# A change to a kernel

A Trainium2 kernel in raw Bass. Each change is traced through the code before it is run; then its result is given, and at the end why.

## The inputs

From the reference program:

~~~python
kernel_name = 'mk_adj_preln_d1_adj_r2_5b83a6'
_drawn_inputs = setup_inputs
def setup_inputs(seed: int=0):
    np.random.seed(seed)
    _w = jnp.asarray
    def _rec_inputs():
        import jax
        import jax.numpy as jnp
        _gk = jax.random.key(seed)
        x = 0.0001732 + 1 * jax.random.normal(jax.random.fold_in(_gk, 1), (5120, 64), jnp.float32)
        _a = jax.random.bernoulli(jax.random.fold_in(_gk, 2), 0.000390625, (5120, 5120))
        _af = _a.astype(jnp.float32)
        _af = _af * jax.random.uniform(jax.random.fold_in(_gk, 3), (5120, 5120), jnp.float32, 0.05, 0.02)
        adj = _af
        return (x, adj)
    x, adj = _rec_inputs()
    def _L0_gnn_setup():
        import jax, jax.numpy as jnp
        import numpy as np
        N_USERS = 2048
        N_ITEMS = 3072
        EMB = 64
        LN_EPS = 1e-05
        key = jax.random.key(seed)
        ks = jax.random.split(key, 10)
        N = N_USERS + N_ITEMS
        ego = jax.random.normal(ks[0], (N, EMB), jnp.float32)
        adj = (jax.random.uniform(ks[1], (N, N), jnp.float32) < 0.01).astype(jnp.float32) * 0.02
        xav = float(np.sqrt(6.0 / (EMB + EMB)))
        W_u = jax.random.uniform(ks[2], (EMB, EMB), jnp.float32, -xav, xav)
        W_i = jax.random.uniform(ks[3], (EMB, EMB), jnp.float32, -xav, xav)
        diag_u = jax.random.uniform(ks[4], (N_USERS,), jnp.float32, 0.99, 1.01)
        diag_i = jax.random.uniform(ks[5], (N_ITEMS,), jnp.float32, 0.99, 1.01)
        par_u = jax.random.uniform(ks[6], (2,), jnp.float32, 0.0, 0.99)
        par_i = jax.random.uniform(ks[7], (2,), jnp.float32, 0.0, 0.99)
        ln_gamma = jnp.ones((EMB,), jnp.float32)
        ln_beta = jnp.zeros((EMB,), jnp.float32)
        return {'ego_embeddings': ego, 'adj': adj, 'W_u': W_u, 'diag_u': diag_u, 'par_u': par_u, 'W_i': W_i, 'diag_i': diag_i, 'par_i': par_i, 'ln_gamma': ln_gamma, 'ln_beta': ln_beta}
    _L0_gnn_all = _L0_gnn_setup()
    _L0_gnn_in = {k: v for k, v in _L0_gnn_all.items() if k in ('W_u', 'diag_u', 'par_u', 'W_i', 'diag_i', 'par_i', 'ln_gamma', 'ln_beta')}
    del _L0_gnn_all
    return {'x': x, 'adj': adj, 'L0_gnn_W_u': _L0_gnn_in['W_u'], 'L0_gnn_diag_u': _L0_gnn_in['diag_u'], 'L0_gnn_par_u': _L0_gnn_in['par_u'], 'L0_gnn_W_i': _L0_gnn_in['W_i'], 'L0_gnn_diag_i': _L0_gnn_in['diag_i'], 'L0_gnn_par_i': _L0_gnn_in['par_i'], 'L0_gnn_ln_gamma': _L0_gnn_in['ln_gamma'], 'L0_gnn_ln_beta': _L0_gnn_in['ln_beta']}
def setup_inputs(seed=0):
    import zlib
    import numpy as np
    out = dict(_drawn_inputs(seed))
    spreads = {'L0_gnn_ln_gamma': (1.0, 0.2), 'L0_gnn_ln_beta': (0.0, 0.1)}
    factors = {'L0_gnn_diag_u': 8.0, 'L0_gnn_W_i': 4.257, 'L0_gnn_diag_i': 8.0}
    for name, (base, spread) in spreads.items():
        noise = np.random.default_rng([zlib.crc32(name.encode()), seed]).standard_normal(out[name].shape)
        drawn = base * np.exp(spread * noise) if base else spread * noise
        out[name] = jnp.asarray(drawn.astype(out[name].dtype))
    for name, factor in factors.items():
        out[name] = (out[name] * factor).astype(out[name].dtype)
    return out
~~~

## The kernel

This version passes the check below.

~~~python
import numpy as np
import concourse.bass as bass
from concourse import mybir
from contextlib import ExitStack
FP32 = mybir.dt.float32
ALU = mybir.AluOpType
ACT = mybir.ActivationFunctionType
AX = mybir.AxisListType
P = 128
N = 5120
D = 64
USERS = 2048
EPS = 1e-5
TILES = N // P
USER_TILES = USERS // P
ITEM_TILES = TILES - USER_TILES
CHUNK = 8
CHUNKS = TILES // CHUNK
W = 256
KB = W // P
STRIPS = N // W
PAIRS = STRIPS // 2
HALF = CHUNK // 2 * P
TURN = 16
Q = 32
QUADS = P // Q
PE_CHUNK = 0
BATCH = 2
BATCHES = (CHUNKS - 1) // BATCH
BATCH_COLS = BATCH * CHUNK * P
COPIES = [(u, a) for a in range(QUADS) for u in range(QUADS)]
POOL_COPIES, ACT_COPIES, DVE_COPIES = COPIES[0:2], COPIES[2:9], COPIES[9:16]
GROUP = 512 // P
GROUPS = CHUNK * KB // GROUP
USES = 1 + GROUPS
assert USES % 2 == 1
def gnn_kernel(nc, x, adj, w_u, diag_u, par_u, w_i, diag_i, par_i, gamma, beta, out, resid_dram):
    def rows_of(t, c):
        lo, hi = c * CHUNK, (c + 1) * CHUNK
        if hi <= USER_TILES:
            return t[0:USERS, :].rearrange("(p r) m -> p r m", r=USER_TILES)[:, lo:hi, :]
        lo, hi = lo - USER_TILES, hi - USER_TILES
        return t[USERS:N, :].rearrange("(p r) m -> p r m", r=ITEM_TILES)[:, lo:hi, :]
    adj_rows = [rows_of(adj, c) for c in range(CHUNKS)]
    x_rows = [rows_of(x, c) for c in range(CHUNKS)]
    out_rows = [rows_of(out, c) for c in range(CHUNKS)]
    resid_rows = [rows_of(resid_dram, c) for c in range(CHUNKS)]
    ctx = ExitStack()
    with ctx:
        def sb(name, shape):
            return ctx.enter_context(nc.sbuf_tensor(name, shape, FP32))
        def sem(name):
            return ctx.enter_context(nc.semaphore(name))
        a_in = sb("a_in", [P, 2 * CHUNKS, CHUNK, W])
        at_pe = sb("at_pe", [P, 2, KB, CHUNK * P])
        at_batch = sb("at_batch", [P, 2, BATCHES, KB, BATCH_COLS])
        moved = sb("moved", [P, BATCHES, KB * BATCH_COLS])
        e_sb = sb("e_sb", [P, TILES, D])
        tT_sb = sb("tT_sb", [P, W])
        t_sb = sb("t_sb", [P, KB, D])
        ident = sb("ident", [P, P])
        fold = sb("fold", [P, D])
        center = sb("center", [P, P])
        gamma_sb = sb("gamma_sb", [P, D])
        eps_sb = sb("eps_sb", [P, 1])
        zero_sb = sb("zero_sb", [P, 1])
        first = at_batch[:, 1, :, :, :].rearrange("p g k n -> p (g k n)")
        first_e = e_sb[:, :, :].rearrange("p r d -> p (r d)")
        last_ = a_in[:, 0:CHUNKS, :, :].rearrange("p s r m -> p (s r m)")
        def cut(base, at, *shape):
            n = int(np.prod(shape))
            v = base[:, at:at + n]
            if len(shape) == 2:
                v = v.rearrange("p (a b) -> p a b", b=shape[1])
            return v
        at = 0
        resid = cut(first, at, TILES, D); at += TILES * D
        h_sb = cut(first, at, TILES, D); at += TILES * D
        hT_sb = cut(first, at, 2, 512); at += 2 * 512
        sq0 = cut(first_e, 0, CHUNKS, 512)
        w2_u = cut(first, at, P); at += P
        w2_i = cut(first, at, P); at += P
        diag_sb = cut(first, at, TILES); at += TILES
        par_sb = cut(first, at, 4); at += 4
        par2_sb = cut(first, at, 2); at += 2
        beta_sb = cut(first, at, D); at += D
        sum0 = cut(first, at, TILES); at += TILES
        var0 = cut(first, at, TILES); at += TILES
        std0 = cut(first, at, TILES); at += TILES
        assert at <= BATCHES * KB * BATCH_COLS
        at = 0
        yT = cut(last_, at, CHUNKS, 512); at += CHUNKS * 512
        sq1 = cut(moved[:, 0, :], 0, CHUNKS, 512)
        y_sb = cut(last_, at, TILES, D); at += TILES * D
        var1 = cut(last_, at, CHUNKS, CHUNK); at += TILES
        std1 = cut(last_, at, CHUNKS, CHUNK); at += TILES
        resid1 = cut(last_, at, TILES, D); at += TILES * D
        assert at <= CHUNKS * CHUNK * W
        acc = ctx.enter_context(nc.psum_tensor("acc", [P, CHUNKS, 512], FP32))
        t_ps = ctx.enter_context(nc.psum_tensor("t_ps", [P, 512], FP32))
        turn = ctx.enter_context(nc.psum_tensor("turn", [P, 2, 512], FP32))
        x_landed = [sem(f"x_landed{c}") for c in range(CHUNKS)]
        small_landed = sem("small_landed")
        a_landed = [sem(f"a_landed{s}") for s in range(2 * CHUNKS)]
        consts_made = sem("consts_made")
        w2_zeroed = sem("w2_zeroed")
        pool_order = sem("pool_order")
        dve_order = sem("dve_order")
        act_order = sem("act_order")
        centered0 = sem("centered0")
        squared0 = sem("squared0")
        var0_made = sem("var0_made")
        std0_made = sem("std0_made")
        h_made = sem("h_made")
        h_transposed = sem("h_transposed")
        hT_copied = sem("hT_copied")
        hw_made = sem("hw_made")
        e_made = sem("e_made")
        resid_made = sem("resid_made")
        resid_parked = sem("resid_parked")
        resid_landed = [sem(f"resid_landed{c}") for c in range(CHUNKS)]
        projected = [[sem(f"projected{b}_{c}") for c in range(CHUNKS)] for b in range(2)]
        batch_moved = [[sem(f"batch_moved{b}_{g}") for g in range(BATCHES)] for b in range(2)]
        transposed = [[sem(f"transposed{b}_{g}") for g in range(BATCHES)] for b in range(2)]
        tT_copied = sem("tT_copied")
        turn_filled = sem("turn_filled")
        turn_emptied = sem("turn_emptied")
        applied = [sem(f"applied{b}") for b in range(2)]
        acc_final = sem("acc_final")
        yT_copied = sem("yT_copied")
        y_centered = sem("y_centered")
        squared1 = sem("squared1")
        var1_made = sem("var1_made")
        std1_made = sem("std1_made")
        y_scaled = sem("y_scaled")
        y_made = sem("y_made")
        out_stored = sem("out_stored")
        def quadrant_copy(b, g, u, a):
            slot = b * CHUNKS + 1 + g * BATCH
            src = a_in[u * Q:(u + 1) * Q, slot:slot + BATCH, :, :].rearrange(
                "p c r (k g i) -> p k (c r) g i", k=KB, g=QUADS)
            dst = moved[a * Q:(a + 1) * Q, g, :].rearrange("p (k r g i) -> p k r g i", k=KB, g=QUADS, i=Q)
            return dst[:, :, :, u, :], src[:, :, :, a, :]
        def wait_batch(engine, i, b, g, peeled):
            if not (peeled and b == 0):
                engine.wait_ge(transposed[1 - b][g], (i + b) * TURN)
            for c in range(1 + g * BATCH, 1 + (g + 1) * BATCH):
                engine.wait_ge(a_landed[b * CHUNKS + c], (i + 1) * TURN)
        with nc.Block() as block:
            @block.sync
            def _(sp):
                for c in range(CHUNKS):
                    sp.dma_start(resid[:, c * CHUNK:(c + 1) * CHUNK, :], x_rows[c]).then_inc(x_landed[c], 16)
                def load(b, c, column):
                    slot = b * CHUNKS + c
                    sp.dma_start(a_in[:, slot, :, :], adj_rows[c][:, :, bass.ds(column, W)])\
                        .then_inc(a_landed[slot], 16)
                for b in range(2):
                    for c in range(CHUNKS):
                        load(b, c, b * W)
                for c in range(CHUNKS):
                    sp.wait_ge(resid_made, c + 1)
                    sp.dma_start(resid_rows[c], resid[:, c * CHUNK:(c + 1) * CHUNK, :]).then_inc(resid_parked, 16)
                with sp.Fori(1, PAIRS) as i:
                    for b in range(2):
                        for c in range(CHUNKS):
                            if c != PE_CHUNK:
                                sp.wait_ge(batch_moved[b][(c - 1) // BATCH], i * TURN)
                            sp.wait_ge(projected[b][c], i * TURN)
                            load(b, c, (i * 2 + b) * W)
                sp.wait_ge(acc_final, 1)
                for c in range(CHUNKS):
                    sp.dma_start(resid1[:, c * CHUNK:(c + 1) * CHUNK, :], resid_rows[c]).then_inc(resid_landed[c], 16)
                for c in range(CHUNKS):
                    sp.wait_ge(y_made, c + 1)
                    sp.dma_start(out_rows[c], y_sb[:, c * CHUNK:(c + 1) * CHUNK, :]).then_inc(out_stored, 16)
                sp.wait_ge(out_stored, 16 * CHUNKS)
            @block.gpsimd
            def _(pool):
                g = nc.gpsimd
                g.memset(ident[:, :], 0.0).then_inc(pool_order, 1)
                g.memset(fold[:, :], 0.0).then_inc(pool_order, 1)
                g.memset(center[:, :], 0.0).then_inc(pool_order, 1)
                g.memset(w2_u, 0.0).then_inc(w2_zeroed, 1)
                g.memset(w2_i, 0.0).then_inc(w2_zeroed, 1)
                g.memset(eps_sb[:, :], EPS).then_inc(consts_made, 1)
                g.memset(zero_sb[:, :], 0.0).then_inc(pool_order, 1)
                pool.wait_ge(pool_order, 4)
                g.memset(center[0:D, 0:D], -1.0 / D).then_inc(pool_order, 1)
                g.memset(center[D:P, D:P], -1.0 / D).then_inc(pool_order, 1)
                pool.wait_ge(pool_order, 6)
                g.affine_select(out=ident[:, :], in_=ident[:, :], compare_op=ALU.not_equal, fill=1.0,
                                base=0, pattern=[[-1, P]], channel_multiplier=1).then_inc(consts_made, 1)
                g.affine_select(out=fold[:, :], in_=fold[:, :], compare_op=ALU.not_equal, fill=1.0,
                                base=0, pattern=[[-1, D]], channel_multiplier=1).then_inc(pool_order, 1)
                pool.wait_ge(pool_order, 7)
                g.affine_select(out=fold[:, :], in_=fold[:, :], compare_op=ALU.not_equal, fill=1.0,
                                base=-D, pattern=[[-1, D]], channel_multiplier=1).then_inc(consts_made, 1)
                g.affine_select(out=center[:, :], in_=center[:, :], compare_op=ALU.not_equal, fill=1.0 - 1.0 / D,
                                base=0, pattern=[[-1, P]], channel_multiplier=1).then_inc(consts_made, 1)
                def move_pair(i, peeled):
                    for b in range(2):
                        for g in range(BATCHES):
                            wait_batch(pool, i, b, g, peeled)
                            for n, (u, a) in enumerate(POOL_COPIES):
                                dst, src = quadrant_copy(b, g, u, a)
                                if n == 0:
                                    zero = zero_sb[u * Q:(u + 1) * Q, :].unsqueeze(2).unsqueeze(3).to_broadcast(
                                        [Q, KB, BATCH * CHUNK, Q])
                                    nc.gpsimd.tensor_tensor(dst, src, zero, ALU.subtract)\
                                        .then_inc(batch_moved[b][g], 1)
                                else:
                                    nc.gpsimd.tensor_copy(dst, src).then_inc(batch_moved[b][g], 1)
                for c in range(CHUNKS):
                    r = resid[:, c * CHUNK:(c + 1) * CHUNK, :]
                    pool.wait_ge(h_made, c + 1)
                    nc.gpsimd.tensor_tensor(r, r, h_sb[:, c * CHUNK:(c + 1) * CHUNK, :], ALU.add).then_inc(pool_order, 1)
                pool.wait_ge(small_landed, 16 * 10)
                for c in range(CHUNKS):
                    r = resid[:, c * CHUNK:(c + 1) * CHUNK, :]
                    pool.wait_ge(pool_order, 8 + c)
                    nc.gpsimd.tensor_tensor(r, r, beta_sb.unsqueeze(1).to_broadcast([P, CHUNK, D]), ALU.add)\
                        .then_inc(resid_made, 1)
                pool.wait_ge(consts_made, 4)
                pool.wait_ge(resid_made, CHUNKS)
                move_pair(0, True)
                with pool.Fori(1, PAIRS) as i:
                    move_pair(i, False)
                for g in range(BATCHES):
                    pool.wait_ge(batch_moved[1][g], PAIRS * TURN)
                for c in range(CHUNKS):
                    y = y_sb[:, c * CHUNK:(c + 1) * CHUNK, :]
                    pool.wait_ge(resid_landed[c], 16)
                    pool.wait_ge(y_scaled, c + 1)
                    nc.gpsimd.tensor_tensor(y, y, resid1[:, c * CHUNK:(c + 1) * CHUNK, :], ALU.add).then_inc(y_made, 1)
            @block.scalar
            def _(act):
                s = nc.scalar
                act.dma_start(diag_sb[:, 0:USER_TILES], diag_u.rearrange("(p r) -> p r", p=P)).then_inc(small_landed, 16)
                act.dma_start(diag_sb[:, USER_TILES:TILES], diag_i.rearrange("(p r) -> p r", p=P)).then_inc(small_landed, 16)
                act.dma_start(par_sb[:, 0:2], par_u.unsqueeze(0).to_broadcast([P, 2])).then_inc(small_landed, 16)
                act.dma_start(par_sb[:, 2:4], par_i.unsqueeze(0).to_broadcast([P, 2])).then_inc(small_landed, 16)
                act.dma_start(gamma_sb[:, :], gamma.unsqueeze(0).to_broadcast([P, D])).then_inc(small_landed, 16)
                act.dma_start(beta_sb, beta.unsqueeze(0).to_broadcast([P, D])).then_inc(small_landed, 16)
                act.wait_ge(w2_zeroed, 2)
                act.dma_start(w2_u[0:D, 0:D], w_u).then_inc(small_landed, 16)
                act.dma_start(w2_u[D:P, D:P], w_u).then_inc(small_landed, 16)
                act.dma_start(w2_i[0:D, 0:D], w_i).then_inc(small_landed, 16)
                act.dma_start(w2_i[D:P, D:P], w_i).then_inc(small_landed, 16)
                act.wait_ge(consts_made, 4)
                for c in range(CHUNKS):
                    act.wait_ge(centered0, c + 1)
                    s.activation(sq0[:, c, :], h_sb[:, c * CHUNK:(c + 1) * CHUNK, :].rearrange("p r d -> p (r d)"),
                                 ACT.Square).then_inc(squared0, 1)
                for c in range(CHUNKS):
                    act.wait_ge(var0_made, c + 1)
                    s.activation(std0[:, c * CHUNK:(c + 1) * CHUNK], var0[:, c * CHUNK:(c + 1) * CHUNK],
                                 ACT.Sqrt, scale=1.0 / D, bias=eps_sb[:, 0:1]).then_inc(std0_made, 1)
                for c in range(CHUNKS):
                    act.wait_ge(h_transposed, c + 1)
                    if c >= 2:
                        act.wait_ge(hw_made, c - 1)
                    s.copy(hT_sb[:, c % 2, :], turn[:, 0, :]).then_inc(hT_copied, 1)
                def take_t(st):
                    act.wait_ge(turn_filled, st * USES)
                    s.copy(t_sb[:, :, :].rearrange("p k d -> p (k d)"), turn[:, 0, 0:KB * D]).then_inc(turn_emptied, 1)
                def pair(i, peeled):
                    for b in range(2):
                        st = i * 2 + b
                        if not (peeled and b == 0):
                            take_t(st)
                        for n in range(GROUPS):
                            act.wait_ge(turn_filled, st * USES + 1 + n)
                            s.copy(at_pe[:, b, :, :].rearrange("p k n -> p (k n)")[:, n * 512:(n + 1) * 512],
                                   turn[:, (1 + n) % 2, :]).then_inc(turn_emptied, 1)
                        for g in range(BATCHES):
                            wait_batch(act, i, b, g, peeled)
                            for u, a in ACT_COPIES:
                                dst, src = quadrant_copy(b, g, u, a)
                                s.copy(dst, src).then_inc(batch_moved[b][g], 1)
                pair(0, True)
                with act.Fori(1, PAIRS) as i:
                    pair(i, False)
                take_t(STRIPS)
                def copy_yT(c):
                    act.wait_ge(acc_final, c + 1)
                    s.copy(yT[:, c, :], acc[:, c, :]).then_inc(yT_copied, 1)
                copy_yT(0)
                copy_yT(1)
                for c in range(CHUNKS):
                    act.wait_ge(y_centered, c + 1)
                    s.activation(sq1[:, c, :], acc[:, c, :], ACT.Square).then_inc(squared1, 1)
                    if c + 2 < CHUNKS:
                        copy_yT(c + 2)
                    act.wait_ge(var1_made, c + 1)
                    s.activation(std1[:, c, :], var1[:, c, :], ACT.Sqrt, scale=1.0 / D,
                                 bias=eps_sb[:, 0:1]).then_inc(std1_made, 1)
            @block.vector
            def _(dve):
                v = nc.vector
                done = [0]
                def ordered(ins):
                    done[0] += 1
                    ins.then_inc(dve_order, 1)
                    dve.wait_ge(dve_order, done[0])
                def tiles(t, c):
                    return t[:, c * CHUNK:(c + 1) * CHUNK, :]
                def per_tile(t, c):
                    return t[:, c * CHUNK:(c + 1) * CHUNK].unsqueeze(2).to_broadcast([P, CHUNK, D])
                for c in range(CHUNKS):
                    dve.wait_ge(x_landed[c], 16)
                    sums = sum0[:, c * CHUNK:(c + 1) * CHUNK]
                    ordered(v.reduce_sum(sums, tiles(resid, c), AX.X))
                    ordered(v.tensor_scalar(sums, sums, 1.0 / D, None, ALU.mult))
                    v.tensor_tensor(tiles(h_sb, c), tiles(resid, c), per_tile(sum0, c), ALU.subtract)\
                        .then_inc(centered0, 1)
                for c in range(CHUNKS):
                    dve.wait_ge(squared0, c + 1)
                    v.reduce_sum(var0[:, c * CHUNK:(c + 1) * CHUNK],
                                 sq0[:, c, :].rearrange("p (r d) -> p r d", d=D), AX.X).then_inc(var0_made, 1)
                dve.wait_ge(small_landed, 16 * 10)
                for j, (lo, hi) in enumerate(((0, USER_TILES), (USER_TILES, TILES))):
                    ordered(v.tensor_tensor(par2_sb[:, j:j + 1], par_sb[:, 2 * j:2 * j + 1],
                                            par_sb[:, 2 * j + 1:2 * j + 2], ALU.mult))
                    ordered(v.tensor_scalar(diag_sb[:, lo:hi], diag_sb[:, lo:hi], par2_sb[:, j:j + 1], None, ALU.mult))
                for c in range(CHUNKS):
                    dve.wait_ge(std0_made, c + 1)
                    r = std0[:, c * CHUNK:(c + 1) * CHUNK]
                    ordered(v.reciprocal(r, r))
                    v.scalar_tensor_tensor(out=tiles(h_sb, c), in0=tiles(h_sb, c), scalar=0.0,
                                           in1=per_tile(std0, c), op0=ALU.max, op1=ALU.mult).then_inc(h_made, 1)
                for c in range(CHUNKS):
                    dve.wait_ge(hw_made, c + 1)
                    ordered(v.tensor_tensor(tiles(e_sb, c), acc[:, c, :].rearrange("p (r d) -> p r d", d=D),
                                            per_tile(diag_sb, c), ALU.mult))
                    v.tensor_tensor(tiles(e_sb, c), tiles(e_sb, c), tiles(h_sb, c), ALU.add).then_inc(e_made, 1)
                def copy_batch(i, b, g, peeled=False):
                    wait_batch(dve, i, b, g, peeled)
                    for u, a in DVE_COPIES:
                        dst, src = quadrant_copy(b, g, u, a)
                        v.tensor_copy(dst, src).then_inc(batch_moved[b][g], 1)
                def transpose_batch(i, b, g):
                    dve.wait_ge(batch_moved[b][g], (i + 1) * TURN)
                    v.transpose(at_batch[:, b, g, :, :].rearrange("p k n -> p (k n)"), moved[:, g, :])\
                        .then_inc(transposed[b][g], TURN)
                def pair(i, peeled):
                    for b in range(2):
                        copy_batch(i, b, 0, peeled)
                        if peeled and b == 1:
                            dve.wait_ge(resid_parked, 16 * CHUNKS)
                        if not (peeled and b == 0):
                            transpose_batch(i + b - 1, 1 - b, 1)
                        copy_batch(i, b, 1, peeled)
                        dve.wait_ge(projected[b][CHUNKS - 1], (i + 1) * TURN)
                        v.tensor_copy(tT_sb[:, :], t_ps[:, 0:W]).then_inc(tT_copied, 1)
                        if not peeled:
                            dve.wait_ge(applied[b], i * TURN)
                        transpose_batch(i, b, 0)
                pair(0, True)
                with dve.Fori(1, PAIRS) as i:
                    pair(i, False)
                transpose_batch(PAIRS - 1, 1, 1)
                def by_half(t, c):
                    return tiles(t, c).rearrange("p (h r) d -> p r h d", h=2)
                for c in range(CHUNKS):
                    dve.wait_ge(squared1, c + 1)
                    v.reduce_sum(var1[:, c, :], sq1[:, c, :].rearrange("p (r d) -> p r d", d=D), AX.X)\
                        .then_inc(var1_made, 1)
                    dve.wait_ge(std1_made, c + 1)
                    ordered(v.reciprocal(std1[:, c, :], std1[:, c, :]))
                    rstd = std1[:, c, :].unsqueeze(2).to_broadcast([P, CHUNK, D])
                    ys = sq1[:, c, :].rearrange("p (r d) -> p r d", d=D)
                    ordered(v.tensor_tensor(ys, acc[:, c, :].rearrange("p (r d) -> p r d", d=D), rstd, ALU.mult))
                    v.tensor_tensor(by_half(y_sb, c), ys.rearrange("p (r h) d -> p r h d", h=2),
                                    gamma_sb[:, :].unsqueeze(1).unsqueeze(1).to_broadcast([P, CHUNK // 2, 2, D]),
                                    ALU.mult).then_inc(y_scaled, 1)
            @block.tensor
            def _(pe):
                t = nc.tensor
                pe.wait_ge(consts_made, 4)
                pe.wait_ge(small_landed, 16 * 10)
                for c in range(CHUNKS):
                    pe.wait_ge(h_made, c + 1)
                    if c:
                        pe.wait_ge(hT_copied, c)
                    for j in range(CHUNK // 2):
                        pairs = h_sb[:, c * CHUNK + 2 * j:c * CHUNK + 2 * j + 2, :].rearrange("p r d -> p (r d)")
                        ins = t.transpose(turn[:, 0, j * P:(j + 1) * P], pairs, ident[:, :])
                    ins.then_inc(h_transposed, 1)
                    pe.wait_ge(hT_copied, c + 1)
                    w2 = w2_u if c * CHUNK < USER_TILES else w2_i
                    for j in range(CHUNK // 2):
                        ins = t.matmul(acc[:, c, j * P:(j + 1) * P], hT_sb[:, c % 2, j * P:(j + 1) * P], w2,
                                       start=True, stop=True)
                    ins.then_inc(hw_made, 1)
                def fill_turn(st, slot, n, first_strip):
                    use = 1 + n
                    if use >= 2 and not (first_strip and use == 2):
                        pe.wait_ge(turn_emptied, st * USES + use - 2)
                    for j in range(GROUP):
                        r, k = (n * GROUP + j) % CHUNK, (n * GROUP + j) // CHUNK
                        ins = t.transpose(turn[:, use % 2, j * P:(j + 1) * P],
                                          a_in[:, slot, r, k * P:(k + 1) * P], ident[:, :])
                    ins.then_inc(turn_filled, 1)
                def project(st, i, b, first_strip=False):
                    for c in range(CHUNKS):
                        slot = b * CHUNKS + c
                        pe.wait_ge(a_landed[slot], (i + 1) * TURN)
                        if first_strip:
                            pe.wait_ge(e_made, c + 1)
                        for r in range(CHUNK):
                            if c == PE_CHUNK and r % 2 == 0:
                                fill_turn(st, slot, r // 2, first_strip)
                            o = (r % 2) * D
                            ins = t.matmul(t_ps[o:o + D, 0:W], e_sb[:, c * CHUNK + r, :], a_in[:, slot, r, :],
                                           start=(c == 0 and r < 2), stop=(c == CHUNKS - 1 and r >= CHUNK - 2))
                        ins.then_inc(projected[b][c], TURN)
                def turn_t(st):
                    pe.wait_ge(tT_copied, st + 1)
                    pe.wait_ge(turn_emptied, (st + 1) * USES - 1)
                    for k in range(KB):
                        ins = t.matmul(turn[:, 0, k * D:(k + 1) * D], tT_sb[:, k * P:(k + 1) * P], fold[:, :],
                                       start=True, stop=True)
                    ins.then_inc(turn_filled, 1)
                def apply(st, i, b, begin=False, end=False):
                    pe.wait_ge(turn_emptied, (st + 1) * USES)
                    for c in range(CHUNKS):
                        g, n = divmod(c - 1, BATCH)
                        if c != PE_CHUNK and n == 0:
                            pe.wait_ge(transposed[b][g], (i + 1) * TURN)
                        for k in range(KB):
                            for hf in range(2):
                                if c == PE_CHUNK:
                                    rows = at_pe[:, b, k, hf * HALF:(hf + 1) * HALF]
                                else:
                                    o = n * CHUNK * P + hf * HALF
                                    rows = at_batch[:, b, g, k, o:o + HALF]
                                ins = t.matmul(acc[hf * D:(hf + 1) * D, c, :], t_sb[:, k, :], rows,
                                               start=(begin and k == 0), stop=(end and k == KB - 1))
                        if end:
                            ins.then_inc(acc_final, 1)
                    if not end:
                        ins.then_inc(applied[b], TURN)
                project(0, 0, 0, first_strip=True)
                turn_t(0)
                project(1, 0, 1)
                apply(0, 0, 0, begin=True)
                with pe.Fori(1, PAIRS) as i:
                    turn_t(i * 2 - 1)
                    project(i * 2, i, 0)
                    apply(i * 2 - 1, i - 1, 1)
                    turn_t(i * 2)
                    project(i * 2 + 1, i, 1)
                    apply(i * 2, i, 0)
                turn_t(STRIPS - 1)
                apply(STRIPS - 1, PAIRS - 1, 1, end=True)
                for c in range(CHUNKS):
                    pe.wait_ge(yT_copied, c + 1)
                    for r in range(CHUNK // 2):
                        ins = t.matmul(acc[:, c, r * P:(r + 1) * P], yT[:, c, r * P:(r + 1) * P], center[:, :],
                                       start=True, stop=True)
                    ins.then_inc(y_centered, 1)
_INS = ['x', 'adj', 'L0_gnn_W_u', 'L0_gnn_diag_u', 'L0_gnn_par_u', 'L0_gnn_W_i', 'L0_gnn_diag_i', 'L0_gnn_par_i',
        'L0_gnn_ln_gamma', 'L0_gnn_ln_beta']
def kernel(**inputs):
    import numpy as _np
    import concourse.bacc as _bacc
    from concourse import mybir as _mybir
    from concourse.bass_utils import run_bass_kernel_spmd as _run
    nc = _bacc.Bacc("TRN2", target_bir_lowering=False, num_devices=1)
    arrays, args = {}, []
    for name in _INS:
        a = _np.ascontiguousarray(inputs[name])
        arrays[f"in_{name}_dram"] = a
        args.append(nc.dram_tensor(f"in_{name}_dram", a.shape, _mybir.dt.from_np(a.dtype), kind="ExternalInput").ap())
    out = nc.dram_tensor("out_0_dram", (N, D), _mybir.dt.float32, kind="ExternalOutput").ap()
    resid = nc.dram_tensor("resid_dram", (N, D), _mybir.dt.float32, kind="Internal").ap()
    gnn_kernel(nc, *args, out, resid)
    r = _run(nc, [arrays], core_ids=[0])
    return r.results[0]["out_0_dram"]
~~~

## The check

Each version is built for the chip and then run in the instruction-level simulator with its race detector on. The run must end, and the outputs must be finite and agree with the reference within bounds. A version can fail by a data race, a semaphore race, a deadlock, NaN or inf, wrong values, a read of memory that it has not written, or a refusal by the build. The simulator fills memory that was never written with NaN and refuses most reads of bytes that still belong to an earlier tile.

## Change 1, to the kernel above

~~~diff
--- before.py
+++ after.py
@@ -32,8 +32,7 @@
 POOL_COPIES, ACT_COPIES, DVE_COPIES = COPIES[0:2], COPIES[2:9], COPIES[9:16]
 GROUP = 512 // P
 GROUPS = CHUNK * KB // GROUP
-USES = 1 + GROUPS
-assert USES % 2 == 1
+assert GROUPS % 2 == 0
 def gnn_kernel(nc, x, adj, w_u, diag_u, par_u, w_i, diag_i, par_i, gamma, beta, out, resid_dram):
     def rows_of(t, c):
         lo, hi = c * CHUNK, (c + 1) * CHUNK
@@ -59,7 +58,6 @@
         tT_sb = sb("tT_sb", [P, W])
         t_sb = sb("t_sb", [P, KB, D])
         ident = sb("ident", [P, P])
-        fold = sb("fold", [P, D])
         center = sb("center", [P, P])
         gamma_sb = sb("gamma_sb", [P, D])
         eps_sb = sb("eps_sb", [P, 1])
@@ -106,7 +104,6 @@
         w2_zeroed = sem("w2_zeroed")
         pool_order = sem("pool_order")
         dve_order = sem("dve_order")
-        act_order = sem("act_order")
         centered0 = sem("centered0")
         squared0 = sem("squared0")
         var0_made = sem("var0_made")
@@ -125,6 +122,8 @@
         tT_copied = sem("tT_copied")
         turn_filled = sem("turn_filled")
         turn_emptied = sem("turn_emptied")
+        t_turned = sem("t_turned")
+        t_made = sem("t_made")
         applied = [sem(f"applied{b}") for b in range(2)]
         acc_final = sem("acc_final")
         yT_copied = sem("yT_copied")
@@ -179,23 +178,17 @@
             def _(pool):
                 g = nc.gpsimd
                 g.memset(ident[:, :], 0.0).then_inc(pool_order, 1)
-                g.memset(fold[:, :], 0.0).then_inc(pool_order, 1)
                 g.memset(center[:, :], 0.0).then_inc(pool_order, 1)
                 g.memset(w2_u, 0.0).then_inc(w2_zeroed, 1)
                 g.memset(w2_i, 0.0).then_inc(w2_zeroed, 1)
                 g.memset(eps_sb[:, :], EPS).then_inc(consts_made, 1)
                 g.memset(zero_sb[:, :], 0.0).then_inc(pool_order, 1)
-                pool.wait_ge(pool_order, 4)
+                pool.wait_ge(pool_order, 3)
                 g.memset(center[0:D, 0:D], -1.0 / D).then_inc(pool_order, 1)
                 g.memset(center[D:P, D:P], -1.0 / D).then_inc(pool_order, 1)
-                pool.wait_ge(pool_order, 6)
+                pool.wait_ge(pool_order, 5)
                 g.affine_select(out=ident[:, :], in_=ident[:, :], compare_op=ALU.not_equal, fill=1.0,
                                 base=0, pattern=[[-1, P]], channel_multiplier=1).then_inc(consts_made, 1)
-                g.affine_select(out=fold[:, :], in_=fold[:, :], compare_op=ALU.not_equal, fill=1.0,
-                                base=0, pattern=[[-1, D]], channel_multiplier=1).then_inc(pool_order, 1)
-                pool.wait_ge(pool_order, 7)
-                g.affine_select(out=fold[:, :], in_=fold[:, :], compare_op=ALU.not_equal, fill=1.0,
-                                base=-D, pattern=[[-1, D]], channel_multiplier=1).then_inc(consts_made, 1)
                 g.affine_select(out=center[:, :], in_=center[:, :], compare_op=ALU.not_equal, fill=1.0 - 1.0 / D,
                                 base=0, pattern=[[-1, P]], channel_multiplier=1).then_inc(consts_made, 1)
                 def move_pair(i, peeled):
@@ -218,10 +211,10 @@
                 pool.wait_ge(small_landed, 16 * 10)
                 for c in range(CHUNKS):
                     r = resid[:, c * CHUNK:(c + 1) * CHUNK, :]
-                    pool.wait_ge(pool_order, 8 + c)
+                    pool.wait_ge(pool_order, 6 + c)
                     nc.gpsimd.tensor_tensor(r, r, beta_sb.unsqueeze(1).to_broadcast([P, CHUNK, D]), ALU.add)\
                         .then_inc(resid_made, 1)
-                pool.wait_ge(consts_made, 4)
+                pool.wait_ge(consts_made, 3)
                 pool.wait_ge(resid_made, CHUNKS)
                 move_pair(0, True)
                 with pool.Fori(1, PAIRS) as i:
@@ -247,7 +240,7 @@
                 act.dma_start(w2_u[D:P, D:P], w_u).then_inc(small_landed, 16)
                 act.dma_start(w2_i[0:D, 0:D], w_i).then_inc(small_landed, 16)
                 act.dma_start(w2_i[D:P, D:P], w_i).then_inc(small_landed, 16)
-                act.wait_ge(consts_made, 4)
+                act.wait_ge(consts_made, 3)
                 for c in range(CHUNKS):
                     act.wait_ge(centered0, c + 1)
                     s.activation(sq0[:, c, :], h_sb[:, c * CHUNK:(c + 1) * CHUNK, :].rearrange("p r d -> p (r d)"),
@@ -261,18 +254,13 @@
                     if c >= 2:
                         act.wait_ge(hw_made, c - 1)
                     s.copy(hT_sb[:, c % 2, :], turn[:, 0, :]).then_inc(hT_copied, 1)
-                def take_t(st):
-                    act.wait_ge(turn_filled, st * USES)
-                    s.copy(t_sb[:, :, :].rearrange("p k d -> p (k d)"), turn[:, 0, 0:KB * D]).then_inc(turn_emptied, 1)
                 def pair(i, peeled):
                     for b in range(2):
                         st = i * 2 + b
-                        if not (peeled and b == 0):
-                            take_t(st)
                         for n in range(GROUPS):
-                            act.wait_ge(turn_filled, st * USES + 1 + n)
+                            act.wait_ge(turn_filled, st * GROUPS + n + 1)
                             s.copy(at_pe[:, b, :, :].rearrange("p k n -> p (k n)")[:, n * 512:(n + 1) * 512],
-                                   turn[:, (1 + n) % 2, :]).then_inc(turn_emptied, 1)
+                                   turn[:, n % 2, :]).then_inc(turn_emptied, 1)
                         for g in range(BATCHES):
                             wait_batch(act, i, b, g, peeled)
                             for u, a in ACT_COPIES:
@@ -281,7 +269,6 @@
                 pair(0, True)
                 with act.Fori(1, PAIRS) as i:
                     pair(i, False)
-                take_t(STRIPS)
                 def copy_yT(c):
                     act.wait_ge(acc_final, c + 1)
                     s.copy(yT[:, c, :], acc[:, c, :]).then_inc(yT_copied, 1)
@@ -343,9 +330,15 @@
                     dve.wait_ge(batch_moved[b][g], (i + 1) * TURN)
                     v.transpose(at_batch[:, b, g, :, :].rearrange("p k n -> p (k n)"), moved[:, g, :])\
                         .then_inc(transposed[b][g], TURN)
+                def add_halves(st):
+                    dve.wait_ge(t_turned, st + 1)
+                    halves = t_ps[:, W:W + KB * P].rearrange("p (k h d) -> p k h d", k=KB, h=2)
+                    v.tensor_tensor(t_sb[:, :, :], halves[:, :, 0, :], halves[:, :, 1, :], ALU.add).then_inc(t_made, 1)
                 def pair(i, peeled):
                     for b in range(2):
                         copy_batch(i, b, 0, peeled)
+                        if not (peeled and b == 0):
+                            add_halves(i * 2 + b - 1)
                         if peeled and b == 1:
                             dve.wait_ge(resid_parked, 16 * CHUNKS)
                         if not (peeled and b == 0):
@@ -359,6 +352,7 @@
                 pair(0, True)
                 with dve.Fori(1, PAIRS) as i:
                     pair(i, False)
+                add_halves(STRIPS - 1)
                 transpose_batch(PAIRS - 1, 1, 1)
                 def by_half(t, c):
                     return tiles(t, c).rearrange("p (h r) d -> p r h d", h=2)
@@ -377,7 +371,7 @@
             @block.tensor
             def _(pe):
                 t = nc.tensor
-                pe.wait_ge(consts_made, 4)
+                pe.wait_ge(consts_made, 3)
                 pe.wait_ge(small_landed, 16 * 10)
                 for c in range(CHUNKS):
                     pe.wait_ge(h_made, c + 1)
@@ -394,12 +388,11 @@
                                        start=True, stop=True)
                     ins.then_inc(hw_made, 1)
                 def fill_turn(st, slot, n, first_strip):
-                    use = 1 + n
-                    if use >= 2 and not (first_strip and use == 2):
-                        pe.wait_ge(turn_emptied, st * USES + use - 2)
+                    if not (first_strip and n < 2):
+                        pe.wait_ge(turn_emptied, st * GROUPS + n - 1)
                     for j in range(GROUP):
                         r, k = (n * GROUP + j) % CHUNK, (n * GROUP + j) // CHUNK
-                        ins = t.transpose(turn[:, use % 2, j * P:(j + 1) * P],
+                        ins = t.transpose(turn[:, n % 2, j * P:(j + 1) * P],
                                           a_in[:, slot, r, k * P:(k + 1) * P], ident[:, :])
                     ins.then_inc(turn_filled, 1)
                 def project(st, i, b, first_strip=False):
@@ -417,13 +410,13 @@
                         ins.then_inc(projected[b][c], TURN)
                 def turn_t(st):
                     pe.wait_ge(tT_copied, st + 1)
-                    pe.wait_ge(turn_emptied, (st + 1) * USES - 1)
                     for k in range(KB):
-                        ins = t.matmul(turn[:, 0, k * D:(k + 1) * D], tT_sb[:, k * P:(k + 1) * P], fold[:, :],
-                                       start=True, stop=True)
-                    ins.then_inc(turn_filled, 1)
+                        ins = t.transpose(t_ps[:, W + k * P:W + (k + 1) * P], tT_sb[:, k * P:(k + 1) * P],
+                                          ident[:, :])
+                    ins.then_inc(t_turned, 1)
                 def apply(st, i, b, begin=False, end=False):
-                    pe.wait_ge(turn_emptied, (st + 1) * USES)
+                    pe.wait_ge(turn_emptied, (st + 1) * GROUPS)
+                    pe.wait_ge(t_made, st + 1)
                     for c in range(CHUNKS):
                         g, n = divmod(c - 1, BATCH)
                         if c != PE_CHUNK and n == 0:
~~~

### Trace

1. Hunks in order.
   - Constants: `USES` goes, leaving `GROUPS` = 8*2/4 = 4.
   - SBUF: `fold` goes. Semaphores: `act_order` goes, `t_turned` and `t_made` arrive.
   - Pool: three fold instructions go, and the `pool_order` and `consts_made` targets are renumbered, also on ACT and PE.
   - ACT: `take_t` goes; group copies read `turn[:, n % 2, :]` and count by `GROUPS`.
   - DVE: `add_halves(st)` reads `t_ps[:, 256:512]` and writes `t_sb`. It is placed after `copy_batch(i, b, 0)` and once at the end.
   - PE: `fill_turn` has a new wait and bank. `turn_t` transposes into `t_ps` columns 256..511, using `ident`. `apply` waits on `turn_emptied` and `t_made`.

2. Pool counts. `pool_order` takes ident, center and zero memsets (3), then two center memsets (5). The waits for 3 and 5 each need every increment issued so far, so they are exact. The first resid add brings the count to 6, and `6 + c` names add c exactly. `consts_made` takes eps, ident and center, so 3 is the full count on Pool, ACT and PE. `center` is filled after wait 5, which covers its memsets. These counts close.

3. Removed names. `fold` was read only in the old `turn_t`, and `act_order` has no use in the printed code. `ident` is complete once PE passes `wait_ge(consts_made, 3)`.

4. The `turn` ring. Does the renumbering still protect each bank?
   - Strip 0: n=0 and n=1 skip the wait. Bank 0 was last read by the hT copies, and PE waited for `hT_copied` 5; bank 1 has no earlier reader. n=2 waits for 1, the copy of n=0; n=3 waits for 2.
   - Strip 1: n=0 waits for 3, the copy of strip 0's n=2, which held bank 0. n=1 waits for 4.
   - Strip 19: n=0 waits for 75, the copy of strip 18's n=2.
   - ACT at strip 19, n=3 waits for `turn_filled` 80, the 80th increment. The ring closes, and the neighbouring banks differ.

5. `at_pe[:, b]` reuse. ACT's first copy of strip 2 needs `turn_filled` 9, which comes from `project(2)`. That is issued after `apply(0)` on PE, and the Trainium skill's TensorE page says matmuls complete in program order. The old contents have been read.

6. The transposes' arithmetic. Block k sends `tT_sb[p, k*128+m]` to row m, column 256+k*128+p. Its width is 256+2*128 = 512 fp32, or 2048 bytes, exactly the bank. Rows 0..63 of `tT_sb` hold the even-r partial sums and rows 64..127 the odd ones, so `p (k h d)` with h=2 selects the two halves. The intended sum over h is the same quantity that `fold` gave.

7. `t_sb` lifetime. `add_halves(st)` waits for `t_turned` st+1, issued by PE after `apply(st-1)`, so the old `t_sb` is finished with. `apply(st)` waits for `t_made` st+1. For st=0: `t_turned` 1, then `t_made` 1; for the last, 20 and 20. Read and write are ordered both ways.

8. Is there a cycle? At strip 1, DVE's `add_halves(0)` needs `turn_t(0)`, which needs `tT_copied` 1, already issued by DVE. At strip 2, `add_halves(1)` needs `turn_t(1)`, which follows `apply(0)`. That needs `transposed[0][0]` and `transposed[0][1]` at 16, issued by DVE during strips 0 and 1. DVE then waits for `projected[0][4]` at 32, and `project(2)` depends on nothing later in DVE's stream. At the end, `add_halves(19)` needs `turn_t(19)`, which follows `apply(18)`, whose transposes precede. No cycle appears.

9. The accumulation flags in the `t_ps` bank. Could the transposes break the sum in columns 0..255? `turn_t(st)` stands between finished `project(st)` and unstarted `project(st+1)`, and its `tT_copied` wait protects the copied data. The first matmuls of `project(st+1)`, with `start`, clear bits over the bank but leave data in columns 256..511. The data is safe in this respect.

10. The same bank in time. PE's stream is `turn_t(0)`, `project(1, 0, 1)`, `apply(0, ...)`. The wait for `t_made` sits in `apply`, after the whole projection. `project(1)` writes `t_ps[o:o + D, 0:W]`; its waits are `a_landed` of slots 5..9 at 16 and, in `fill_turn`, `turn_emptied` 3, 4, 5, 6. ACT advances that last semaphore without DVE's add. Nothing makes these matmuls wait for `add_halves(0)`.

11. From DVE's side: after `t_turned` reaches 1, `v.tensor_tensor(t_sb[:, :, :], halves[:, :, 0, :], halves[:, :, 1, :], ALU.add)` reads columns 256..511 of `t_ps`, all four quadrants. `project(1)` increments `projected[1][c]`, but DVE reads that semaphore only later, before the tT copy. So neither side orders the read against the writes. Columns are disjoint, yet bank and quadrants are shared. The Trainium skill's PSUM page says such an access pair by two engines collides even at different addresses. The same holds for every later st except 19: there PE goes on to `apply`, which waits for `t_made`.

12. Can timing hide it? PE enters `project(1)` directly after the event that releases the read, and issues 80 fewer than no matmuls is not in question: 5*8 = 40 matmuls of 256 columns follow in `t_ps`. DVE may arrive late because of seven batch copies, but no wait ties it to a gap. The removed version read strip results from `turn` bank 0 on ACT, a bank `project` refilled only after a `turn_emptied` wait. That separation left with `take_t`.

13. Correction to step 12's wording: the count is simply 40 accumulating matmuls per projection.

14. Operands of the added instruction. Both tensor inputs are in PSUM. The same PSUM page says VectorE may take only one, and that the second otherwise reads as zeros with no error reported. On the chip the odd-tile half would vanish and values would be wrong. Whether the build or simulator objects is not settled by these lines.

15. Weighing. The unordered pair on the `t_ps` bank arises already at strip 0's turn and is present on every schedule as a missing order. The two-PSUM operand is a second fault: wrong values, visible only at the final comparison, or possibly a refusal by the build. The forecast is a PSUM bank conflict between `project(st+1)` and `add_halves(st)`.

Verdict before the run: it fails with a data race (chance of passing: 4 in 100).

### Result

The version was refused by the build.

~~~text
AssertionError: tensor_tensor: in0 and in1 cannot both be in PSUM; an instruction reads at most one non-scalar input from PSUM (copy one to SBUF first)
  line 285, in gnn_kernel: @block.vector
  line 352, in _: pair(0, True)
  line 341, in pair: add_halves(i * 2 + b - 1)
  line 336, in add_halves: v.tensor_tensor(t_sb[:, :, :], halves[:, :, 0, :], halves[:, :, 1, :], ALU.add).then_inc(t_made, 1)
~~~

## Trying a fix

Step 14 found it: `in0` and `in1` are both halves of `t_ps`; one reduction over `h` needs a single PSUM input. Steps 10 and 11 leave a second fault, so `turn_t` must also wait for `t_made` before `project(st+1)` writes that bank.

~~~diff
--- before.py
+++ after.py
@@ -333,6 +333,6 @@
                 def add_halves(st):
                     dve.wait_ge(t_turned, st + 1)
-                    halves = t_ps[:, W:W + KB * P].rearrange("p (k h d) -> p k h d", k=KB, h=2)
-                    v.tensor_tensor(t_sb[:, :, :], halves[:, :, 0, :], halves[:, :, 1, :], ALU.add).then_inc(t_made, 1)
+                    halves = t_ps[:, W:W + KB * P].rearrange("p (k h d) -> p k d h", k=KB, h=2)
+                    v.reduce_sum(t_sb[:, :, :], halves, AX.X).then_inc(t_made, 1)
                 def pair(i, peeled):
                     for b in range(2):
@@ -415,4 +415,5 @@
                                           ident[:, :])
                     ins.then_inc(t_turned, 1)
+                    pe.wait_ge(t_made, st + 1)
                 def apply(st, i, b, begin=False, end=False):
                     pe.wait_ge(turn_emptied, (st + 1) * GROUPS)
~~~

The reduction has one PSUM input and sums the two halves into `[P, KB, D]`. The new wait keeps the next projection out of the bank until DVE has read it. Its risk is a cycle: `add_halves(st)` follows `copy_batch` of strip st+1, whose loads and transposes need PE work only up to `project(st)` and `apply(st-2)`, all issued earlier. The main remaining doubt is whether the build accepts the four-dimensional strided reduction. Chance of passing: 88 in 100.

The patched version passed the check.

The run confirms that the build accepts the four-dimensional `reduce_sum` and that the added wait closes no cycle; the patched version was not run on a chip. The patch cures the operand fault. The reduction was never run without the wait in `turn_t`, so the need for the wait is not proven by a run; it gives up the overlap of `project(st+1)` with `add_halves(st)` and with the `copy_batch` that stands before it in DVE's stream. Copying one half to SBUF would also mend the operands.

## Why change 1 failed

A `tensor_tensor` may take at most one tensor input from PSUM. The PSUM page gives this limit and the build enforces it. Before the change the fold was a matmul with `fold`, whose operands lie in SBUF, and ACT's `s.copy` took a single PSUM input into `t_sb`, so no Vector instruction took the two halves as separate inputs.

On a chip. The build refuses this version, so no program exists and nothing reaches a chip.

The trace in hindsight. The trace reached the cause in step 14 but ranked it second. Operand memories are fixed in the printed line and need no run. The PSUM page states the limit and says that the chip reports no error; that the build enforces it is known only from the message. The check builds first and runs second, so a refusal comes ahead of any race, and the verdict of a data race was wrong. Step 15 held a refusal possible but did not weigh that it is met before any schedule exists.

Step 12's "80 fewer than no matmuls" is meaningless; step 13's 40 is right. Step 3 says that `fold` was read only in the old `turn_t`; Pool's two `affine_select` instructions on `fold` read it too, and the change removes them as well.

Steps 10 and 11 name a second fault, the missing order between `project(st+1)` and `add_halves(st)` on the `t_ps` bank. No run shows it, since the refused version never ran. The patched version has the order: `turn_t(st)` ends with `pe.wait_ge(t_made, st + 1)`. That makes the same wait in `apply` redundant.

To carry over. When a change gives a Vector instruction matmul or transpose results as inputs, check the memory of each tensor input before studying its ordering. Such an instruction, the `MATCH_VALUE_LOAD` pairs that the PSUM page names apart, may read at most one non-scalar input from PSUM, and the build refuses a `tensor_tensor` with two.
